# A change to a kernel

A Trainium2 kernel in raw Bass. Each change is traced through the code before it is run; then its result is given, and at the end why.

## The inputs

The reference program's inputs, by name, type and shape:

~~~text
L0_attn_x: float32 [4, 1024, 128]
L0_attn_norm_w: float32 [128]
L0_attn_norm_b: float32 [128]
L0_attn_W_in: float32 [256, 128]
L0_attn_b_in: float32 [256]
L0_attn_A: float32 [256, 16]
L0_attn_B_ssm: float32 [256, 16]
L0_attn_C_ssm: float32 [256, 16]
L0_attn_W_out: float32 [128, 256]
L0_attn_b_out: float32 [128]
L0_ffn_in_proj_w: float32 [384, 128]
L0_ffn_in_proj_b: float32 [384]
L0_ffn_out_proj_w: float32 [128, 128]
L0_ffn_out_proj_b: float32 [128]
L0_ffn_ln1_g: float32 [128]
L0_ffn_ln1_b: float32 [128]
L0_ffn_ln2_g: float32 [128]
L0_ffn_ln2_b: float32 [128]
L0_ffn_w_group: float32 [128, 4]
L0_ffn_b_group: float32 [4]
L0_ffn_w_expert: float32 [4, 128, 2]
L0_ffn_b_expert: float32 [4, 2]
L0_ffn_w1: float32 [8, 128, 256]
L0_ffn_b1: float32 [8, 256]
L0_ffn_w2: float32 [8, 256, 128]
L0_ffn_b2: float32 [8, 128]
L1_attn_W_kv_down: float32 [128, 128]
L1_attn_W_k_up: float32 [128, 128]
L1_attn_W_v_up: float32 [128, 128]
L1_attn_W_q: float32 [128, 128]
L1_attn_W_q_rope: float32 [128, 32]
L1_attn_W_k_rope: float32 [128, 32]
L1_attn_W_o: float32 [128, 128]
L1_ffn_ln1_w: float32 [128]
L1_ffn_ln1_b: float32 [128]
L1_ffn_w_qkv: float32 [128, 384]
L1_ffn_w_proj: float32 [128, 128]
L1_ffn_ln2_w: float32 [128]
L1_ffn_ln2_b: float32 [128]
L1_ffn_gate_w: float32 [128, 8]
L1_ffn_gate_b: float32 [8]
L1_ffn_w1: float32 [8, 128, 512]
L1_ffn_w2: float32 [8, 512, 128]
~~~

## The kernel

This version passes the check below. Parts that the changes do not touch are left out, as marked.

~~~python
from collections import namedtuple
from contextlib import ExitStack
import numpy as np
import concourse.bass as bass
from concourse import mybir
F32 = mybir.dt.float32
BF16 = mybir.dt.bfloat16
I32 = mybir.dt.int32
ACT = mybir.ActivationFunctionType
ALU = mybir.AluOpType
AX = mybir.AxisListType
B, S, D = 4, 1024, 128
NT = 32
H, HD = 16, 8
UNITS = B * H
PAIRS = UNITS // 2
NPB = 8
EPS = 1e-5
NEG = -1.0e30
AHEAD = 3
ETILES, GROUP = 15, 3
EGROUPS = ETILES // GROUP
SLOTS = 128 * ETILES
WXN, XS, HTN = 3, 3, 3
LEAD = 26
SIDE, PACE, AV_US = 2, 0.5, 1.0
Step = namedtuple("Step", "kind a banks n more")
class Gate:
    def __init__(self, e):
        self.e, self.met = e, {}
    def wait_ge(self, sem, n):
        if n > self.met.get(id(sem), 0):
            self.e.wait_ge(sem, n)
            self.met[id(sem)] = n
COST = {
    "ln_stats": (("DVE", 1.15),), "ln_rate": (("DVE", 1.25), ("POOL", 2.0)), "ln_out": (("POOL", 3.2),),
    "turned": (("PE", 1.1), ("ACT", 0.7)), "qk": (("PE", 0.95),), "qk_out": (("ACT", 1.35),),
    "qk_parts": (("POOL", 3.1), ("SP", 2.0), ("DMA", 2.3)), "rope": (("PE", 0.95),), "rope_mul": (("DVE", 0.7),),
    "rope_out": (("DVE", 0.7), ("ACT", 0.7)), "rope_parts": (("POOL", 3.1), ("SP", 3.8), ("DMA", 2.3)),
    "v": (("PE", 1.1),), "v_out": (("ACT", 1.2),), "max_cut": (("POOL", 1.0),),
    "send": (("PE", 0.25), ("ACT", 0.3), ("SP", 0.7), ("DMA", 2.2)), "os": (("ACT", 0.6),),
    "spread": (("SP", 3.2), ("DMA", 2.2)), "rate_in": (("SP", 0.7), ("DMA", 2.5)), "rate": (("DVE", 1.0),),
    "rate_out": (("SP", 0.7), ("DMA", 2.5)), "rate_back": (("SP", 0.7), ("DMA", 5.5)), "scale": (("POOL", 1.4),),
    "proj": (("PE", 1.1),), "proj_out": (("DVE", 1.2),), "affine": (("POOL", 4.8),), "after0": (("POOL", 7.1),),
    "residual": (("POOL", 2.4),), "logits": (("PE", 0.9), ("DVE", 0.3)), "first": (("DVE", 1.4),),
    "gate0": (("DVE", 1.6), ("ACT", 1.0)), "gate0_end": (("DVE", 1.7),), "gate1": (("DVE", 0.25),),
    "rank": (("PE", 0.9), ("DVE", 1.4)), "place": (("DVE", 1.1),), "whose": (("DVE", 1.1),),
    "scatter": (("POOL", 2.0), ("DMA", 3.5)), "wload": (("POOL", 1.0), ("DMA", 5.0)), "xload": (("SP", 0.7), ("DMA", 4.5)),
    "xturn": (("PE", 0.85), ("ACT", 0.7)), "up": (("PE", 1.1), ("ACT", 0.75)), "down": (("PE", 1.1), ("DVE", 0.3)),
    "ystore": (("SP", 0.7), ("DMA", 3.0)), "collect": (("POOL", 2.0), ("DMA", 4.0)), "add_moe": (("DVE", 2.6),),
    "store": (("DVE", 0.7), ("SP", 0.7)), "fetch": (("SP", 1.4), ("DMA", 3.0)),
}
LATER = 1.0e9
class Order:
    def __init__(self):
        self.steps, self.number, self.step_of = [], {}, {}
        self.uses, self.base = [0] * 8, 4
        self.total = {}
        self.at = {k: 0.0 for k in ("PE", "ACT", "DVE", "POOL", "SP")}
        self.free, self.end = [0.0] * 8, {}
    def do(self, kind, *a, banks=(), after=0.0, frees=True, **more):
        n = self.number.get(kind, 0) + 1
        self.number[kind] = n
        s = Step(kind, a, tuple(banks), n, more)
        self.steps.append(s)
        self.step_of[(kind,) + a] = s
        t = after
        for i, (engine, us) in enumerate(COST.get(kind, ())):
            t = max([t] + [self.free[k] for k, _ in banks if self.free[k] < LATER] if engine == "PE" else [t])
            t = self.spend(engine, t, us)
            if engine != "PE" and (i == 0 or COST[kind][i - 1][0] == "PE"):
                for k, _ in banks:
                    self.free[k] = t
        if not frees:
            for k, _ in banks:
                self.free[k] = LATER
        self.end[(kind,) + a] = t
        return t
    def spend(self, engine, t, us):
        if engine in self.at:
            t = self.at[engine] = max(self.at[engine], t + 0.1) + us
            return t
        return t + us
    def nth(self, kind, *a):
        return self.step_of[(kind,) + a].n
    def bank(self, k):
        self.uses[k] += 1
        return k, self.uses[k]
    def ring(self):
        return sorted(range(self.base, self.base + 3), key=lambda k: self.free[k])
    def misc(self, i=0):
        k = self.ring()[i]
        if self.free[k] >= LATER:
            raise RuntimeError("no bank")
        return self.bank(k)
    def holds(self):
        return any(self.free[k] >= LATER for k in range(self.base, self.base + 3))
    def count(self, name, by):
        self.total[name] = self.total.get(name, 0) + by
        return self.total[name]
class Layer:
    def __init__(self, number):
        self.number, self.causal = number, number == 1
        if self.causal:
            self.mains = [(kt, hh, qh, max(0, 128 * kt - 512 * qh)) for kt in range(8) for hh in range(2)
                          for qh in range(kt // 4, 2)]
            self.q_at, self.k_at = (slice(0, 3, 2), slice(1, 4, 2), slice(4, 5)), (slice(2, 4), slice(1, 5, 3), slice(0, 1))
            self.slots, self.scale = 6, 1.0 / float(np.sqrt(40.0))
        else:
            self.mains = [(kt, hh, qh, 0) for kt in range(8) for hh in (1, 0) for qh in range(2)]
            self.q_at, self.k_at = (slice(3, 6), slice(0, 2), slice(2, 3)), (slice(1, 4), slice(0, 5, 4), slice(5, 6))
            self.slots, self.scale = 16, 1.0 / float(np.sqrt(8.0))
        self.n2 = len(self.mains)
        self.tiles = self.n2 * PAIRS
    def slot(self, u):
        return u % 6 if self.causal else (u + 4 * self.number) % 16
LAYERS = [Layer(i) for i in range(3)]
def user_before(L, u):
    ly = LAYERS[L]
    if u >= ly.slots:
        return L, u - ly.slots
    s = ly.slot(u)
    if L == 0 or (L == 1 and s < 2):
        return None
    if L == 1:
        return 0, max(v for v in range(UNITS) if LAYERS[0].slot(v) // 4 + 2 == s)
    return 1, max(v for v in range(UNITS) if LAYERS[1].slot(v) == 2 + s // 4)
def order_of_work():
    P = Order()
# ... lines 130 to 132 left out
    def run(g):
        for _ in g:
            pass
    def chained(gens):
        gens, live = list(gens), []
        while gens or live:
            if gens:
                live.append(gens.pop(0))
            for _ in range(AHEAD):
                for g in list(live):
                    if next(g, live) is live:
                        live.remove(g)
                    yield 0.0
    def take(name):
        while name in locks:
            yield None
        locks.add(name)
    def ln(site, b, t=0.0):
        for half in range(2):
            t = P.do("ln_stats", site, b, half, after=t)
            yield t
        t = P.do("ln_rate", site, b, after=t)
        yield t
        for half in range(2):
            t = P.do("ln_out", site, b, half, after=t)
            yield t
    def turned(site, b, t=0.0):
        for i in range(2):
            t1 = P.do("turned", site, b, i, banks=(P.misc(),), after=t)
            yield t1 if i else t
    def ssm_in(b):
        yield from ln("s1", b)
        yield from ln("s2", b)
        yield 0.0
        yield from turned("s2", b)
    def next_scratch():
        mo["scratch"] = 1 - mo["scratch"]
        return mo["scratch"]
    def parts(kind, L, b, c, which, rows, copies, s, t):
        scratch_user[s] = ((b, s, P.count(("parts", b, s), 16 * copies)),)
        return P.do(kind + "_parts", L, b, c, which, slot=s, rows=rows, after=t)
    def qkv(L, b, t=0.0):
        ly = LAYERS[L]
# ... lines 176 to 205 left out
    def norm_qkv(L, b, t=0.0):
# ... lines 207 to 218 left out
    def project(site, b):
        L = int(site[1])
# ... lines 221 to 233 left out
    def dispatch(M, b, t):
        yield t
        k = P.misc()
        t = P.do("rank", M, b, banks=(k,), after=t, frees=False)
        yield t
        t = P.do("place", M, b, banks=(k,), after=t)
        yield t
        t = P.do("whose", M, b, after=t)
        for i in range(4):
            yield t - 0.5
            P.do("scatter", M, b, i, total=P.count(("scatter", b), 32), after=t)
    def experts(M, b):
        first = mo["tile"]
# ... lines 247 to 249 left out
        def xload(q, t=0.0):
            if q < EGROUPS:
                k = (first // GROUP + q) % XS
                here["x", q] = P.do("xload", M, b, q, slot=k, total=P.count(("xload", k), 16), after=t)
        def wload(j):
            if j < ETILES:
                k = j if last and j >= WXN else (first + j) % WXN
                t = here["down", j - WXN] if j >= WXN and not last else 0.0
                here["w", j] = P.do("wload", M, b, j, slot=k, total=P.count(("wload", k), 16), after=t)
        def up(j):
            here["up", j] = P.do("up", M, b, j, banks=(P.misc(),))
        def down(j):
            here["down", j] = P.do("down", M, b, j, banks=(P.misc(),))
            freed.append(j)
            if j % GROUP == GROUP - 1:
                k = P.step_of["xload", M, b, j // GROUP].more["slot"]
                t = P.do("ystore", M, b, j // GROUP, total=P.count(("ystore", k), 16), after=here["down", j])
                here["y", j // GROUP] = t
                xload(j // GROUP + 2, t)
        def xturn(q):
            if q < EGROUPS:
                here["turned", q] = P.do("xturn", M, b, q, banks=(P.misc(),), after=here["x", q])
# ... lines 272 to 313 left out
    def collect(M, b):
        t = max(P.end["ystore", M, b, q] for q in range(EGROUPS))
        for i in range(4):
            t1 = P.do("collect", M, b, i, total=P.count(("collect", b), 32), stored=[P.total["ystore", k] for k in range(XS)],
                      after=t)
            yield t1 - 4.0 if i < 3 else t1
# ... lines 320 to 342 left out
    def between(b):
        yield from take(b % 2)
        yield from project("p1", b)
        yield from norm_qkv(2, b, P.end["proj_out", "p1", b, 2 * b + 1])
# ... lines 347 to 366 left out
    def one_step(w):
        w[0] = next(w[2], LATER)
        holder[:] = [w] if P.holds() else []
        if w[0] == LATER:
            work.remove(w)
            ended.add(w[1])
    def beside(now):
        for w in holder or work[:SIDE]:
            if w[0] is None:
                one_step(w)
            if w in work and w[0] is not None and w[0] <= now:
                one_step(w)
                return True
        return False
    def finish(key):
        while key not in ended:
            beside(min(w[0] for w in holder or work[:SIDE] if w[0] is not None))
    main_bank, max_bank, tile_end, unit_end, sent, av_end = {}, {}, {}, {}, {}, {}
    units = [(ly.number, u + hh, qt) for ly in LAYERS for u in range(0, UNITS, 2) for qt in range(8) for hh in range(2)]
    halves = [(ly.number, t) for ly in LAYERS for t in range(0, ly.tiles, 2)]
    heads = [(ly.number, u) for ly in LAYERS for u in range(UNITS)]
    groups = [(ly.number, q) for ly in LAYERS for q in range(ly.tiles // 4)]
    thirds, take_units = 0, []
    for h in range(-LEAD, len(halves)):
        n = -(thirds // 3)
        thirds += 4 if h >= 0 and LAYERS[halves[h][0]].causal else 3
        n += thirds // 3
        take_units.append(units[thirds // 3 - n:thirds // 3])
    pair_end = {(L, t // LAYERS[L].n2): h for h, (L, t) in enumerate(halves)}
    to_fetch, to_cut, to_send, to_av, to_spread = list(heads), [], [], list(groups), []
    def fetch():
        L, u = to_fetch[0]
        ly = LAYERS[L]
        if u % H == 0:
            finish(("qkv", L, u // H))
        before = user_before(L, u)
        if before is not None:
            lb = LAYERS[before[0]]
            before = main_bank[before[0], lb.n2 * (before[1] // 2 + 1) - 1]
        n = 2 + 2 * (u < ly.slots) if not ly.causal else (8 if u % H < ly.slots else 4) + (u < ly.slots)
        P.do("fetch", L, u, before=before, total=P.count(("slot", ly.slot(u)), 16 * n),
             zero=P.count("zero", 1) if ly.causal and u >= ly.slots else 0)
        to_fetch.pop(0)
    def may_fetch(now):
        if not to_fetch:
            return False
        L, u = to_fetch[0]
        before = user_before(L, u)
        if u % H == 0 and ("qkv", L, u // H) not in ended:
            return False
        if before is not None:
            last = (before[0], LAYERS[before[0]].n2 * (before[1] // 2 + 1) - 1)
            if last not in tile_end or tile_end[last] > now:
                return False
        return True
    def cut():
        L, u = to_cut.pop(0)
        t = P.do("max_cut", L, u, bank=max_bank[L, u, 7], after=unit_end[L, u, 7])
        to_send.append((t, L, u))
    def send():
        t, L, u = to_send.pop(0)
        sent[L, u] = P.do("send", L, u, banks=(P.misc(),), total=P.count(("sent", u % 4), 16), after=t)
    def spread():
        t, L, pr = to_spread.pop(0)
        b = pr // 8
        if pr % 8 == 0 and (L, b) > (0, 1):
            finish(("W", L, b - 2) if b >= 2 else ("W", L - 1, b + 2))
        P.do("spread", L, pr, total=P.count(("spread", pr % 2), 80), after=t)
        if pr % 8 == 7:
            work.append([P.end["spread", L, pr], ("qkv", L + 1, b), (ffn0, between, ffn1)[L](b)])
    def av():
        L, gg = to_av.pop(0)
        per = LAYERS[L].n2 // 4
        t = max(tile_end[L, 4 * gg + i] for i in range(4))
        last = gg % per == per - 1
        bank = P.bank(3) if gg % per == 0 else P.step_of["av", L, gg - 1].banks[0]
        P.do("av", L, gg, banks=(bank,), done=0 if last else P.count("av", 1))
        if gg % per == 0:
            t = max(t, P.free[3])
        av_end[L, gg] = P.spend("PE", t, AV_US)
        if last:
            P.do("os", L, gg // per, banks=(bank,), after=av_end[L, gg])
            to_spread.append((P.end["os", L, gg // per], L, gg // per))
    def score(h):
        mains, us, L = (), [], None
        if 0 <= h < len(halves):
            L, t = halves[h]
            mains = [(t + i, P.bank(k)) for i, k in enumerate(P.ring()[0:2])]
            main_bank.update(((L, t), k) for t, k in mains)
        for a in take_units[h + LEAD]:
            k = 4 + 2 * (P.count("unit", 1) % 2)
            max_bank[a] = P.bank(k)
            us.append((a, max_bank[a]))
        P.do("score", h, L=L, mains=mains, units=us)
        pe = P.at["PE"]
        for i in range(2):
            for t, (k, _) in mains[i:i + 1]:
                ly = LAYERS[L]
                kt, hh, qh, c0 = ly.mains[t % ly.n2]
                if kt == 0:
                    pe = max(pe, sent[L, 2 * (t // ly.n2) + hh])
                pe = max(pe, P.free[k]) + (0.22 if not ly.causal else 0.3 + (512 - c0) / 2400)
                before = tile_group(L, t, NPB)
                ready = max(pe, av_end[before] if before is not None else 0.0)
                P.free[k] = tile_end[L, t] = P.spend("ACT", ready, 0.07 + (512 - c0) / 970)
            for (Lu, u, qt), (k, _) in us:
                n = 128 * (qt + 1) if LAYERS[Lu].causal else 1024
                pe = max(pe, P.free[k]) if i == 0 else pe
                pe += n / 4800 if LAYERS[Lu].causal else 0.02 if mains else 0.22
                if i == 1:
                    P.free[k] = unit_end[Lu, u, qt] = P.spend("DVE", pe, 0.15 + n / 950)
                    if qt == 7:
                        to_cut.append((Lu, u))
        P.at["PE"] = pe
    def tile_group(L, t, back):
        if t >= back:
            return L, (t - back) // 4
        return (L - 1, (LAYERS[L - 1].tiles + t - back) // 4) if L else None
    def can_score(h):
        t = [sorted(P.free[k] for k in range(3))[1]] if 0 <= h < len(halves) else [0.0]
        n = P.total.get("unit", 0)
        t += [P.free[4 + 2 * ((n + 1 + i) % 2)] for i, _ in enumerate(take_units[h + LEAD][:2])]
        return max(t)
    P.do("begin")
    run(chained(ssm_in(b) for b in range(B)))
# ... lines 492 to 499 left out
    P.base = 0
    P.free = [P.at["PE"]] * 8
# ... lines 502 to 539 left out
    P.main_bank = main_bank
    return P
M0, E0, M1 = 96, 104, 61
def build(nc, ins, out):
    P = order_of_work()
    steps, step_of = P.steps, P.step_of
    with ExitStack() as ctx:
        def sb(name, shape, dt=F32):
            return ctx.enter_context(nc.sbuf_tensor(name, shape, dt))
        def sem(name):
            return ctx.enter_context(nc.semaphore(name))
        X = sb("X", [128, NT, 128])
        Z = sb("Z", [128, NT, 128])
        W = sb("W", [128, 16, 128])
        ZT = sb("ZT", [128, 2048])
        VP = sb("VP", [128, NT, 168])
        PB = sb("PB", [128, NPB, 512])
        OS = sb("OS", [128, 2, 512])
        WT = sb("WT", [128, 2440])
        RK = sb("RK", [128, 12288])
        SC = sb("SC", [128, 2, 1280])
        YR = sb("YR", [64, 512])
        RP = sb("RP", [64, 2048])
        WX = sb("WX", [128, WXN, 1024])
        XSB = sb("XSB", [128, XS, 128 * GROUP])
        XT = sb("XT", [128, 2, 128 * GROUP])
        HT = sb("HT", [128, HTN, 512])
        identf = sb("identf", [128, 128])
        identb = sb("identb", [128, 128], BF16)
        maskb = sb("maskb", [128, 256], BF16)
# ... lines 570 to 576 left out
        halves = sb("halves", [128, 8])
# ... lines 578 to 582 left out
        OHB = sb("OHB", [128, 64], BF16)
        IX = sb("IX", [128, 8], I32)
        WI = sb("WI", [128, ETILES], I32)
        gb = sb("gb", [128, 20])
        DC = sb("DC", [128, 128])
        idx = sb("idx", [128, 8])
        rk = sb("rk", [128, 24])
        bank = [ctx.enter_context(nc.psum_tensor(f"bank{i}", [128, 512], F32))[:, :] for i in range(4)]
        unit = [ctx.enter_context(nc.psum_tensor(f"unit{i}", [128, 1024], F32)) for i in range(2)]
        bank += [unit[i // 2][:, 512 * (i % 2):512 * (i % 2) + 512] for i in range(4)]
        QD = nc.dram_tensor("q_parts", (B, 6, 128, 1024), BF16, kind="Internal").ap()
        KD = nc.dram_tensor("k_parts", (B, 6, 128, 1024), BF16, kind="Internal").ap()
        RQD = nc.dram_tensor("rq_parts", (B, 5, 32, 1024), BF16, kind="Internal").ap()
        XSD = [nc.dram_tensor("x_sorted%d" % b, (SLOTS, 128), F32, kind="Internal").ap() for b in range(B)]
        YSD = [nc.dram_tensor("y_sorted%d" % b, (SLOTS, 128), F32, kind="Internal").ap() for b in range(B)]
        DEN = nc.dram_tensor("sums", (B, 16, 1024), F32, kind="Internal").ap()
        REC = nc.dram_tensor("rates", (B, 16, 1024), F32, kind="Internal").ap()
        RKD = nc.dram_tensor("rk_parts", (B, 5, 32, 1024), BF16, kind="Internal").ap()
# ... lines 601 to 612 left out
        spread_sem = [sem("spread%d" % k) for k in range(2)]
# ... lines 614 to 624 left out
        VH = VP[:, :, 0:144].rearrange("p t (h c) -> p t h c", c=9)
        WL = WT[:, 576:1920]
        WF = WL[:, 896:1216]
        rp = (WL[:, 1216:1280], WL[:, 1280:1344])
        ZS, WS = RK[:, 0:4096], RK[:, 5632:9728].rearrange("p (t d) -> p t d", d=128)
# ... lines 630 to 641 left out
        LN_OF = {"s1": (X, Z), "s2": (Z, WS), "n0": (X, Z), "g0": (Z, Z), "a0": (Z, Z), "n1": (X, Z), "m2": (X, Z),
                 "n2": (Z, W), "g1": (Z, W)}
        TURN_OF = {"s2": (WS, 0), "n0": (Z, None), "g0": (Z, None), "n1": (Z, None),
                   "n2": (W, 24), "g1": (W, 26)}
        W2 = WT[:, 1920:2440]
        W_QKV = ((WT[:, 0:128], WT[:, 128:256], WT[:, 256:384]), (WL[:, 448:576], WF[:, 0:128], WF[:, 128:256]),
                 (W2[:, 0:128], W2[:, 128:256], W2[:, 256:384]))
        B_QK = ((cols[:, 4:5], cols[:, 5:6]), (cols[:, 6:7], cols[:, 6:7]), (cols[:, 6:7], cols[:, 6:7]))
        def slot(L, u, k, r0=0, r1=128):
            s, r = LAYERS[L].slot(u), 0
            o = 2048 * s + 512 * k
            if not LAYERS[L].causal:
                o, r = 4096 + 1024 * (s // 2) + 512 * k, 64 * (s % 2)
            return RK[r + r0:r + r1, o:o + 512].bitcast(BF16)
        def scratch(s, rows):
            return (SC[0:rows, s, 0:512], SC[0:rows, s, 512:1024].bitcast(BF16), SC[0:rows, s, 1024:1280].bitcast(BF16))
        def weights(k):
            return WX[:, k, :] if k < WXN else RK[:, 1024 * (k - WXN):1024 * (k - WXN) + 1024]
        def expert(s):
            nf, wx = (2, 4)[s.a[0]], weights(s.more["slot"])
            return (wx[:, 0:128 * nf], wx[:, 128 * nf:256 * nf], wx[:, 512:514], wx[:, 514:642])
        def toks(t, b):
            return t[:, 8 * (b % 2):8 * (b % 2) + 8, :] if t is W else t[:, 8 * b:8 * b + 8, :]
        def by_vector(site, b):
            return site in ("s1", "s2") or (site, b) in (("n0", 0), ("g1", B - 1))
        def heads_of(b):
            return toks(W, b).rearrange("p a b -> p (a b)")
        def rates_of(b):
            return ZT[:, 1024 * (b % 2):1024 * (b % 2) + 1024]
        def turned_cols(t, n=1):
            return ZT[:, 128 * (t % 16):128 * (t % 16) + 128 * n]
        def g3(i, k):
            return gs[:, i, 0:8 * k].rearrange("p (t k) -> p t k", k=k)
        def g1(i):
            return gs[:, i, 0:8]
        def wide(ap, k, n=8):
            return ap.unsqueeze(2).broadcast_to((128, n, k))
        def taken(g, uses):
            for k, n in uses:
                g.wait_ge(bank_free[k], n)
        def filled(g, uses):
            for k, n in uses:
                g.wait_ge(bank_full[k], n)
        def open_banks(g, uses):
            for k, n in uses:
                g.wait_ge(bank_free[k], n - 1)
        def av_ended(g, L, t):
            s = step_of["av", L, t // 4]
            if s.more["done"]:
                g.wait_ge(av_done, s.more["done"])
            else:
                filled(g, s.banks)
        def loaded(g, *names):
            for n in names:
                g.wait_ge(ld[n], 16)
        def after_w(g, L, b):
            if b >= 2 or L:
                site, v = L if b >= 2 else L - 1, b - 2 if b >= 2 else b + 2
                if site == 0:
                    g.wait_ge(moe_added, P.nth("add_moe", v))
                elif site == 1:
                    filled(g, step_of["turned", "n2", v, 1].banks)
                else:
                    g.wait_ge(stored, P.nth("store", v, 2 * v + 1))
        def sorted_t(M, b, j):
            x = step_of["xturn", M, b, j // GROUP]
            return XT[:, x.n % 2, 128 * (j % GROUP):128 * (j % GROUP) + 128]
        def prob(L, t):
            return PB[:, t % NPB, :]
        def tile_before(L, t, back):
            return (L, t - back) if t >= back else (L - 1, LAYERS[L - 1].tiles + t - back) if L else None
        def tensor(e):
            g = Gate(e)
            def main(L, t, use):
                ly, (k, n) = LAYERS[L], use
                kt, hh, qh, c0 = ly.mains[t % ly.n2]
                u = 2 * (t // ly.n2) + hh
                qs, ks = slice(512 * qh + c0, 512 * qh + 512), slice(128 * kt, 128 * kt + 128)
                diag = ly.causal and kt // 4 == qh
                if kt == 0:
                    g.wait_ge(sent_sem[u % 4], step_of["send", L, u].more["total"])
                g.wait_ge(bank_free[k], n - 1)
                if ly.causal:
                    e.matmul(bank[k][:, c0:512], slot(L, u, 1)[:, ks], slot(L, u, 0)[:, qs], start=True, stop=False)
                    p = e.matmul(bank[k][:, c0:512], slot(L, u, 3)[:, ks], slot(L, u, 2)[:, qs], start=False, stop=not diag)
                else:
                    p = e.matmul(bank[k][:, :], slot(L, u, 1, 0, 64)[:, ks], slot(L, u, 0, 0, 64)[:, qs], start=True, stop=True)
                if diag:
                    p = e.matmul(bank[k][:, c0:c0 + 128], identb[:, :], maskb[:, 128:256], start=False, stop=True)
                p.then_inc(bank_full[k], 1)
            def maximum(v, i, use):
                (L, u, qt), (k, n) = v, use
                ly, rows = LAYERS[L], 128 if LAYERS[L].causal else M1
                end = 128 * (qt + 1) if ly.causal else 1024
                c0, c1 = 512 * i, min(512 * i + 512, end)
                if c0 >= end:
                    return
                if qt == 0 and i == 0:
                    f = step_of["fetch", L, u].more
                    g.wait_ge(slot_sem[ly.slot(u)], f["total"])
                    g.wait_ge(zeroed, f["zero"])
                    loaded(g, "idb", "mask")
                if i == 0:
                    g.wait_ge(bank_free[k + 1], P.uses[k + 1])
                    g.wait_ge(bank_free[k], n - 1)
                diag = ly.causal and c1 == end
                p = e.matmul(unit[k // 2 - 2][:, c0:c1], slot(L, u, 0, 0, rows)[:, 128 * qt:128 * qt + 128],
                             slot(L, u, 1, 0, rows)[:, c0:c1], start=True, stop=not diag)
                if diag:
                    p = e.matmul(unit[k // 2 - 2][:, c1 - 128:c1], identb[:, :], maskb[:, 0:128], start=False, stop=True)
                if c1 == end:
                    p.then_inc(bank_full[k], 1)
            for s in steps:
# ... lines 755 to 768 left out
                elif kind == "ssm":
# ... lines 770 to 779 left out
                    p.then_inc(bank_full[k1], 1)
                    g.wait_ge(bank_free[k2], n2 - 1)
                    for i, rep in enumerate((a_rep, b_rep)):
                        for c in range(2):
# ... lines 784 to 806 left out
                elif kind == "fold":
                    (k, n), = s.banks
                    loaded(g, "w_l1")
                    g.wait_ge(bank_free[k], n - 1)
                    e.matmul(bank[k][:, 0:320], WL[:, 0:128], WL[:, 128:448], start=True, stop=True).then_inc(bank_full[k], 1)
                elif kind == "qk":
                    L, b, c, which = a
# ... lines 814 to 818 left out
                    g.wait_ge(bank_free[k], n - 1)
                    e.matmul(bank[k][:, :], W_QKV[L][which], turned_cols(4 * c, 4), start=True, stop=True).then_inc(bank_full[k], 1)
                elif kind == "rope":
                    L, b, c, i = a
                    (k, n), = s.banks
                    g.wait_ge(rope_w, 1)
                    g.wait_ge(bank_free[k], n - 1)
                    e.matmul(bank[k][0:64, :], rp[i], turned_cols(4 * c, 4), start=True, stop=True).then_inc(bank_full[k], 1)
                elif kind == "v":
                    L, b, c = a
# ... lines 829 to 834 left out
                elif kind == "score":
                    for i in range(2):
                        if s.a[0] % 2 == 0:
                            for t, use in s.more["mains"][i:i + 1]:
                                main(s.more["L"], t, use)
                            for v, use in s.more["units"]:
                                maximum(v, i, use)
                        else:
                            for v, use in s.more["units"]:
                                maximum(v, i, use)
                            for t, use in s.more["mains"][i:i + 1]:
                                main(s.more["L"], t, use)
                elif kind == "send":
# ... lines 848 to 851 left out
                    g.wait_ge(bank_free[k], n - 1)
                    e.transpose(bank[k][0:24, 0:64].bitcast(BF16), pts[:, 0:24], identb[:, :]).then_inc(bank_full[k], 1)
                elif kind == "av":
                    L, q = a
                    ly = LAYERS[L]
                    (k, n), = s.banks
                    g.wait_ge(pool_init, 1)
                    pr = 4 * q // ly.n2
                    taken(g, step_of["v_out", L, pr // 8, 2 * (pr // 8) + 1].banks)
                    taken(g, [P.main_bank[L, 4 * q + 3]])
                    g.wait_ge(bank_free[k], n - 1)
                    for t in range(4 * q, 4 * q + 4):
                        kt, hh, qh, c0 = ly.mains[t % ly.n2]
                        h, j = 2 * (pr % 8) + hh, 2 * hh + qh
                        p = e.matmul(bank[k][32 * j:32 * j + 32, c0:512], VP[:, 8 * (pr // 8) + kt, 9 * h:9 * h + 32],
                                     prob(L, t)[:, c0:512], start=(kt == 0), stop=(kt == (3 + 4 * qh if ly.causal else 7)))
                    p.then_inc(av_done if s.more["done"] else bank_full[k], 1)
                elif kind == "proj":
                    site, b, c = a
                    (k, n), = s.banks
                    wo = {"p0": WT[:, 384:512], "p1": WL[:, 640:768], "p2": W2[:, 384:512]}[site]
                    loaded(g, {"p0": "w_l0", "p1": "w_l1", "p2": "w_l2"}[site])
                    g.wait_ge(scaled, P.nth("scale", int(site[1]), b, c % 2))
                    g.wait_ge(bank_free[k], n - 1)
                    for j in range(4):
                        t = 4 * (c % 2) + j
                        p = e.matmul(bank[k][:, 128 * j:128 * j + 128], heads_of(b)[:, 128 * t:128 * t + 128], wo, start=True, stop=True)
                    p.then_inc(bank_full[k], 1)
                elif kind == "logits":
# ... lines 881 to 886 left out
                    for j in range(8):
                        p = e.matmul(bank[k][:, wd * j:wd * j + wd], turned_cols(8 * b + j), (WT, W2)[M][:, 512:512 + wd],
                                     start=True, stop=True)
                    p.then_inc(bank_full[k], 1)
                elif kind == "rank":
# ... lines 892 to 898 left out
                    for t in range(1, 8):
                        e.matmul(bank[k][:, 8 * t:64], ones, oh[:, 0:64 - 8 * t], start=False, stop=(t == 7))
                    e.matmul(bank[k][:, 64:128], ones, oh, start=True, stop=True).then_inc(bank_full[k], 1)
                elif kind == "xturn":
                    M, b, q = a
                    (k, n), = s.banks
                    x = step_of["xload", M, b, q].more
                    g.wait_ge(xloaded[x["slot"]], x["total"])
                    g.wait_ge(bank_free[k], n - 1)
                    for j in range(GROUP):
                        p = e.transpose(bank[k][:, 128 * j:128 * j + 128], XSB[:, x["slot"], 128 * j:128 * j + 128], identf[:, :])
                    p.then_inc(bank_full[k], 1)
                elif kind == "up":
                    M, b, j = a
                    (k, n), = s.banks
                    w = step_of["wload", M, b, j]
                    g.wait_ge(wloaded[w.more["slot"]], w.more["total"])
                    taken(g, step_of["xturn", M, b, j // GROUP].banks)
                    g.wait_ge(bank_free[k], n - 1)
# ... lines 918 to 931 left out
        def scalar(e):
            g = Gate(e)
            for s in steps:
# ... lines 935 to 996 left out
                elif kind == "send":
                    L, u = a
                    (k, n), = s.banks
                    g.wait_ge(sent_sem[u % 4], s.more["total"] - 16)
                    g.wait_ge(bank_full[k], n)
                    e.activation(nms[:, u % 4, :], bank[k][0:24, 0:64].bitcast(BF16), ACT.Copy).then_inc(bank_free[k], 1)
                elif kind == "score":
                    for t, (k, n) in s.more["mains"]:
                        L = s.more["L"]
# ... lines 1006 to 1009 left out
                        g.wait_ge(bank_full[k], n)
                        e.activation(prob(L, t)[:, c0:512], bank[k][:, c0:512], ACT.Exp, scale=LAYERS[L].scale).then_inc(bank_free[k], 1)
                elif kind == "os":
                    L, pr = a
                    (k, n), = s.banks
                    if pr >= 2 or L:
                        before = step_of["spread", L if pr >= 2 else L - 1, pr - 2 if pr >= 2 else PAIRS + pr - 2]
                        g.wait_ge(spread_sem[pr % 2], before.more["total"])
                    g.wait_ge(bank_full[k], n)
                    e.activation(OS[:, pr % 2, :], bank[k][:, :], ACT.Copy).then_inc(bank_free[k], 1)
                elif kind == "gate0":
                    b, = a
# ... lines 1022 to 1035 left out
                elif kind == "up":
# ... lines 1037 to 1043 left out
                    if M == 0:
                        g.wait_ge(wloaded[w.more["slot"]], w.more["total"])
                        e.activation(o[:, 0:128], bank[k][:, 0:128], ACT.Relu, bias=expert(w)[2][:, 0:1])
                        e.activation(o[:, 128:256], bank[k][:, 128:256], ACT.Relu, bias=expert(w)[2][:, 1:2]).then_inc(bank_free[k], 1)
                    else:
                        e.activation(o, bank[k][:, :], ACT.Gelu_apprx_tanh).then_inc(bank_free[k], 1)
        def vector(e):
            g = Gate(e)
            seq = [0]
            def tick(p):
                seq[0] += 1
                p.then_inc(v_seq, 1)
            def behind():
                g.wait_ge(v_seq, seq[0])
            for s in steps:
# ... lines 1059 to 1061 left out
                elif kind == "ln_stats":
# ... lines 1063 to 1077 left out
                    else:
                        g.wait_ge(ln_done, P.nth("ln_out", {"s2": "s1", "n2": "m2"}[site], b, 1))
                    for t in range(8 * b + 4 * half, 8 * b + 4 * half + 4):
                        p = e.bn_stats(st[:, t, :], src[:, t, :])
# ... lines 1082 to 1096 left out
                elif kind == "ssm":
                    (k2, n2), = s.banks[2:3]
                    g.wait_ge(bank_full[k2], n2)
                    e.tensor_scalar(bb[:, 0:1], bank[k2][:, 0:1], -1.0, None, ALU.mult).then_inc(ssm_bias, 1)
                    e.tensor_copy(bb[:, 1:2], bank[k2][:, 1:2]).then_inc(bank_free[k2], 1)
# ... lines 1102 to 1160 left out
                elif kind == "score":
                    for (L, u, qt), (k, n) in s.more["units"]:
# ... lines 1163 to 1165 left out
                        e.tensor_reduce(small[:, u % 4, qt:qt + 1], unit[k // 2 - 2][:, 0:128 * (qt + 1) if LAYERS[L].causal else 1024],
                                        AX.X, ALU.max, negate=True).then_inc(bank_free[k], 1)
                elif kind == "rate":
                    g.wait_ge(rate_in, 16 * s.n)
# ... lines 1170 to 1277 left out
                elif kind == "down":
# ... lines 1279 to 1283 left out
                    if M == 0:
                        g.wait_ge(wloaded[w.more["slot"]], w.more["total"])
                        e.tensor_tensor(o, bank[k][:, 0:128], expert(w)[3], ALU.add).then_inc(bank_free[k], 1)
                    else:
                        e.tensor_copy(o, bank[k][:, 0:128]).then_inc(bank_free[k], 1)
                elif kind == "add_moe":
                    b, = a
                    g.wait_ge(collected[b], step_of["collect", 0, b, 3].more["total"])
                    zs, ys = toks(Z, b), toks(W, b)
                    for t in range(8):
# ... lines 1294 to 1296 left out
                elif kind == "store":
                    b, c = a
                    xs = X[:, 4 * c:4 * c + 4, :]
                    g.wait_ge(residual, P.nth("residual", b))
                    g.wait_ge(collected[b], step_of["collect", 1, b, 3].more["total"])
                    e.tensor_tensor(xs, xs, toks(W, b)[:, 4 * (c % 2):4 * (c % 2) + 4, :], ALU.add).then_inc(stored, 1)
        def gpsimd(e):
            g = Gate(e)
            seq = [0]
            def tick(p):
                seq[0] += 1
                p.then_inc(g_seq, 1)
            def behind():
                g.wait_ge(g_seq, seq[0])
            tail = (pool_init, 1)
            for s in steps:
# ... lines 1313 to 1317 left out
                elif kind == "ln_rate":
# ... lines 1319 to 1323 left out
                    behind()
                    e.tensor_tensor(r, ve, halves[:, :], ALU.pow).then_inc(ln_rate, 1)
                    tail = (ln_rate, s.n)
                elif kind == "ssm":
# ... lines 1328 to 1450 left out
        def sync(e):
            g = Gate(e)
            n_out = 0
            for s in steps:
# ... lines 1455 to 1468 left out
                elif kind == "xload":
# ... lines 1470 to 1472 left out
                    if s.n > XS:
                        g.wait_ge(ystored[k], ystores[s.n - 1 - XS].more["total"])
                    e.dma_start(XSB[:, k, :].rearrange("p (j d) -> p j d", d=128),
                                XSD[b][r:r + 128 * GROUP, :].rearrange("(j p) d -> p j d", p=128)).then_inc(xloaded[k], 16)
# ... lines 1477 to 1483 left out
                elif kind == "fetch":
# ... lines 1485 to 1491 left out
                    if ly.causal:
# ... lines 1493 to 1496 left out
                        if h < ly.slots:
                            for k, src in enumerate((RQD[b, 0:3], RKD[b, 2:5], RQD[b, 2:5], RKD[b, 0:3])):
                                e.dma_start(slot(L, u, k, 0, 96), src).then_inc(slot_sem[t], 16)
                    else:
                        if u < ly.slots:
                            e.dma_start(slot(L, u, 0, 48, M1), ins["fill1"][0:M1 - 48, :]).then_inc(slot_sem[t], 16)
                            e.dma_start(slot(L, u, 1, 48, 64), ins["fill1"]).then_inc(slot_sem[t], 16)
                        e.dma_start(slot(L, u, 0, 0, 48), QD[b, :, rows, :]).then_inc(slot_sem[t], 16)
                        e.dma_start(slot(L, u, 1, 0, 48), KD[b, :, rows, :]).then_inc(slot_sem[t], 16)
                elif kind in ("qk_parts", "rope_parts"):
                    L, b, c, which = a
                    ly, t = LAYERS[L], s.more["slot"]
                    _, sp, low = scratch(t, s.more["rows"])
                    tc = slice(512 * (c % 2), 512 * (c % 2) + 512)
                    if kind == "qk_parts":
                        to = [((QD, KD)[which], 0, 128, (ly.q_at, ly.k_at)[which])]
                        g.wait_ge(qk_cut, s.n)
                    else:
                        to = [(RQD, 0, 32, ly.q_at), (RKD, 32, 32, ly.k_at)]
                        g.wait_ge(rope_cut, s.n)
                    for k, src in enumerate((sp[:, 0:512], sp[:, 512:1024], low)):
                        for dd, r0, nr, at in to:
                            o = dd[b, at[k], :, tc].rearrange("m p c -> p m c")
                            e.dma_start(o, src[r0:r0 + nr, :].unsqueeze(1).broadcast_to((nr, o.shape[1], 512))).then_inc(parts_sem[b][t], 16)
                elif kind == "spread":
                    L, pr = a
                    b, o = pr // 8, OS[:, pr % 2, :]
                    taken(g, step_of["os", L, pr].banks)
                    if pr % 8 == 0:
                        after_w(g, L, b)
                    for j in range(4):
                        h, qh = 2 * (pr % 8) + j // 2, j % 2
                        e.dma_start(heads_of(b)[8 * h:8 * h + 8, 512 * qh:512 * qh + 512], o[32 * j:32 * j + 8, :]).then_inc(spread_sem[pr % 2], 16)
                    e.dma_start(DEN[b, 2 * (pr % 8):2 * (pr % 8) + 2, :].rearrange("h (a q) -> (h a) q", a=2),
                                o[8:128:32, :]).then_inc(spread_sem[pr % 2], 16)
                elif kind == "rate_in":
                    L, b = a
                    for i in range(2):
                        g.wait_ge(spread_sem[i], step_of["spread", L, 8 * b + 6 + i].more["total"])
                    e.dma_start(DC[:, :], DEN[b].rearrange("h (a q) -> (h a) q", a=8)).then_inc(rate_in, 16)
                elif kind == "rate_out":
                    L, b = a
                    g.wait_ge(rate, s.n)
                    e.dma_start(REC[b].rearrange("h (a q) -> (h a) q", a=8), DC[:, :]).then_inc(rate_saved, 16)
                elif kind == "rate_back":
                    L, b = a
                    g.wait_ge(rate_saved, 16 * P.nth("rate_out", L, b))
                    e.dma_start(rates_of(b), REC[b].unsqueeze(1).broadcast_to((16, 8, 1024))).then_inc(rate_out, 16)
                elif kind == "send":
                    L, u = a
                    taken(g, s.banks)
                    r = M0 if LAYERS[L].causal else M1
                    e.dma_start(slot(L, u, 0, r, r + 3).rearrange("p (t c) -> p t c", t=8), nms[:, u % 4, :]).then_inc(sent_sem[u % 4], 16)
                elif kind == "store":
# ... lines 1551 to 1573 left out
def kernel(**I):
# ... lines 1575 to 1580 left out
    I = {k: _np.asarray(v) for k, v in I.items()}
    def chunks(a):
        n = a.shape[0] // 128
        return _np.concatenate([a[128 * c:128 * c + 128] for c in range(n)], axis=1)
    def rep4(a):
        z = _np.zeros((a.shape[0], 16), f32)
        return _np.concatenate([a, z] * 4, axis=1)
    def swap(a):
        return _np.concatenate([a[:, 16:32], a[:, 0:16]], axis=1)
# ... lines 1590 to 1598 left out
    rows = _np.stack([I["L0_attn_b_out"], I["L0_ffn_in_proj_b"][256:384], I["L0_ffn_out_proj_b"],
                      I["L0_ffn_ln1_g"], I["L0_ffn_ln1_b"], I["L0_ffn_ln2_g"], I["L0_ffn_ln2_b"]])
# ... lines 1601 to 1603 left out
    mask = _np.concatenate([m_max, m_main], axis=1).astype(ml_dtypes.bfloat16)
# ... lines 1605 to 1622 left out
    be = I["L0_ffn_b_expert"]
# ... lines 1624 to 1642 left out
    for name, a in arrays.items():
        a = _np.ascontiguousarray(a)
        feed[f"in_{name}"] = a
        aps[name] = nc.dram_tensor(f"in_{name}", a.shape, _mybir.dt.from_np(a.dtype), kind="ExternalInput").ap()
    out = nc.dram_tensor("out_0", (B * S, D), F32, kind="ExternalOutput").ap()
# ... lines 1648 to 1651 left out
~~~

## The check

Each version is built for the chip and then run in the instruction-level simulator with its race detector on. The run must end, and the outputs must be finite and agree with the reference within bounds. A version can fail by a data race, a semaphore race, a deadlock, NaN or inf, wrong values, a read of memory that it has not written, or a refusal by the build. The simulator fills memory that was never written with NaN and refuses most reads of bytes that still belong to an earlier tile.

## Change 1, to the kernel above

~~~diff
--- before.py
+++ after.py
@@ -23,7 +23,7 @@
 SLOTS = 128 * ETILES
 WXN, XS, HTN = 3, 3, 3
 LEAD = 26
-SIDE, PACE, AV_US = 2, 0.5, 1.0
+SIDE, PACE = 2, 0.5
 Step = namedtuple("Step", "kind a banks n more")
 class Gate:
     def __init__(self, e):
@@ -102,11 +102,13 @@
     def __init__(self, number):
         self.number, self.causal = number, number == 1
         if self.causal:
-            self.mains = [(kt, hh, qh, max(0, 128 * kt - 512 * qh)) for kt in range(8) for hh in range(2)
-                          for qh in range(kt // 4, 2)]
+            self.tiles_of = ((0, 1, 6, 7), (2, 3, 4, 5))
+            self.mains = [(kt, hh, qh, 128 * sum(q < kt for q in self.tiles_of[qh])) for kt in range(8) for hh in range(2)
+                          for qh in range(2) if kt <= self.tiles_of[qh][-1]]
             self.q_at, self.k_at = (slice(0, 3, 2), slice(1, 4, 2), slice(4, 5)), (slice(2, 4), slice(1, 5, 3), slice(0, 1))
             self.slots, self.scale = 6, 1.0 / float(np.sqrt(40.0))
         else:
+            self.tiles_of = ((0, 1, 2, 3), (4, 5, 6, 7))
             self.mains = [(kt, hh, qh, 0) for kt in range(8) for hh in (1, 0) for qh in range(2)]
             self.q_at, self.k_at = (slice(3, 6), slice(0, 2), slice(2, 3)), (slice(1, 4), slice(0, 5, 4), slice(5, 6))
             self.slots, self.scale = 16, 1.0 / float(np.sqrt(8.0))
@@ -386,12 +388,11 @@
     halves = [(ly.number, t) for ly in LAYERS for t in range(0, ly.tiles, 2)]
     heads = [(ly.number, u) for ly in LAYERS for u in range(UNITS)]
     groups = [(ly.number, q) for ly in LAYERS for q in range(ly.tiles // 4)]
-    thirds, take_units = 0, []
+    sevenths, take_units = 0, []
     for h in range(-LEAD, len(halves)):
-        n = -(thirds // 3)
-        thirds += 4 if h >= 0 and LAYERS[halves[h][0]].causal else 3
-        n += thirds // 3
-        take_units.append(units[thirds // 3 - n:thirds // 3])
+        n = sevenths // 7
+        sevenths += 8 if h >= 0 and LAYERS[halves[h][0]].causal else 7
+        take_units.append(units[n:sevenths // 7])
     pair_end = {(L, t // LAYERS[L].n2): h for h, (L, t) in enumerate(halves)}
     to_fetch, to_cut, to_send, to_av, to_spread = list(heads), [], [], list(groups), []
     def fetch():
@@ -431,7 +432,7 @@
         b = pr // 8
         if pr % 8 == 0 and (L, b) > (0, 1):
             finish(("W", L, b - 2) if b >= 2 else ("W", L - 1, b + 2))
-        P.do("spread", L, pr, total=P.count(("spread", pr % 2), 80), after=t)
+        P.do("spread", L, pr, total=P.count(("spread", pr % 2), 112 if L == 1 else 80), after=t)
         if pr % 8 == 7:
             work.append([P.end["spread", L, pr], ("qkv", L + 1, b), (ffn0, between, ffn1)[L](b)])
     def av():
@@ -443,7 +444,8 @@
         P.do("av", L, gg, banks=(bank,), done=0 if last else P.count("av", 1))
         if gg % per == 0:
             t = max(t, P.free[3])
-        av_end[L, gg] = P.spend("PE", t, AV_US)
+        widest = max(512 - LAYERS[L].mains[(4 * gg + i) % LAYERS[L].n2][3] for i in range(4))
+        av_end[L, gg] = P.spend("PE", t, 0.15 + widest / 600)
         if last:
             P.do("os", L, gg // per, banks=(bank,), after=av_end[L, gg])
             to_spread.append((P.end["os", L, gg // per], L, gg // per))
@@ -465,7 +467,7 @@
                 kt, hh, qh, c0 = ly.mains[t % ly.n2]
                 if kt == 0:
                     pe = max(pe, sent[L, 2 * (t // ly.n2) + hh])
-                pe = max(pe, P.free[k]) + (0.22 if not ly.causal else 0.3 + (512 - c0) / 2400)
+                pe = max(pe, P.free[k]) + (0.22 if not ly.causal else 0.12 + (512 - c0) / 1200)
                 before = tile_group(L, t, NPB)
                 ready = max(pe, av_end[before] if before is not None else 0.0)
                 P.free[k] = tile_end[L, t] = P.spend("ACT", ready, 0.07 + (512 - c0) / 970)
@@ -666,6 +668,12 @@
             return site in ("s1", "s2") or (site, b) in (("n0", 0), ("g1", B - 1))
         def heads_of(b):
             return toks(W, b).rearrange("p a b -> p (a b)")
+        def half_of(L, qh, rows):
+            if not LAYERS[L].causal:
+                return rows[:, 512 * qh:512 * qh + 512]
+            return rows[:, 256:768] if qh else rows.rearrange("p (a c) -> p a c", c=256)[:, 0:4:3, :]
+        def half_as(L, qh, rows):
+            return rows.rearrange("p (a c) -> p a c", c=256) if LAYERS[L].causal and not qh else rows
         def rates_of(b):
             return ZT[:, 1024 * (b % 2):1024 * (b % 2) + 1024]
         def turned_cols(t, n=1):
@@ -712,22 +720,34 @@
             return (L, t - back) if t >= back else (L - 1, LAYERS[L - 1].tiles + t - back) if L else None
         def tensor(e):
             g = Gate(e)
+            def pieces(qh, c0, *tensors):
+                def cut(t, o):
+                    if qh:
+                        return [t[:, c0:512] if o else t[:, 256 + c0:768]]
+                    if c0 >= 256:
+                        return [t[:, c0:512] if o else t[:, 512 + c0:1024]]
+                    if c0:
+                        return [t[:, c0:256], t[:, 256:512] if o else t[:, 768:1024]]
+                    return [t.rearrange("p (a c) -> p a c", c=256)[:, 0:2 if o else 4:1 if o else 3, :]]
+                return list(zip(*(cut(t, i == 0) for i, t in enumerate(tensors))))
             def main(L, t, use):
                 ly, (k, n) = LAYERS[L], use
                 kt, hh, qh, c0 = ly.mains[t % ly.n2]
                 u = 2 * (t // ly.n2) + hh
-                qs, ks = slice(512 * qh + c0, 512 * qh + 512), slice(128 * kt, 128 * kt + 128)
-                diag = ly.causal and kt // 4 == qh
+                ks, diag = slice(128 * kt, 128 * kt + 128), ly.causal and kt in ly.tiles_of[qh]
                 if kt == 0:
                     g.wait_ge(sent_sem[u % 4], step_of["send", L, u].more["total"])
                 g.wait_ge(bank_free[k], n - 1)
                 if ly.causal:
-                    e.matmul(bank[k][:, c0:512], slot(L, u, 1)[:, ks], slot(L, u, 0)[:, qs], start=True, stop=False)
-                    p = e.matmul(bank[k][:, c0:512], slot(L, u, 3)[:, ks], slot(L, u, 2)[:, qs], start=False, stop=not diag)
+                    for first, (o, q0, q2) in enumerate(pieces(qh, c0, bank[k], slot(L, u, 0), slot(L, u, 2))):
+                        mask = diag and not first
+                        e.matmul(o, slot(L, u, 1)[:, ks], q0, start=True, stop=False)
+                        p = e.matmul(o, slot(L, u, 3)[:, ks], q2, start=False, stop=not mask)
+                        if mask:
+                            p = e.matmul(bank[k][:, c0:c0 + 128], identb[:, :], maskb[:, 128:256], start=False, stop=True)
                 else:
-                    p = e.matmul(bank[k][:, :], slot(L, u, 1, 0, 64)[:, ks], slot(L, u, 0, 0, 64)[:, qs], start=True, stop=True)
-                if diag:
-                    p = e.matmul(bank[k][:, c0:c0 + 128], identb[:, :], maskb[:, 128:256], start=False, stop=True)
+                    p = e.matmul(bank[k][:, :], slot(L, u, 1, 0, 64)[:, ks], slot(L, u, 0, 0, 64)[:, 512 * qh:512 * qh + 512],
+                                 start=True, stop=True)
                 p.then_inc(bank_full[k], 1)
             def maximum(v, i, use):
                 (L, u, qt), (k, n) = v, use
@@ -864,7 +884,7 @@
                         kt, hh, qh, c0 = ly.mains[t % ly.n2]
                         h, j = 2 * (pr % 8) + hh, 2 * hh + qh
                         p = e.matmul(bank[k][32 * j:32 * j + 32, c0:512], VP[:, 8 * (pr // 8) + kt, 9 * h:9 * h + 32],
-                                     prob(L, t)[:, c0:512], start=(kt == 0), stop=(kt == (3 + 4 * qh if ly.causal else 7)))
+                                     prob(L, t)[:, c0:512], start=(kt == 0), stop=(kt == (ly.tiles_of[qh][-1] if ly.causal else 7)))
                     p.then_inc(av_done if s.more["done"] else bank_full[k], 1)
                 elif kind == "proj":
                     site, b, c = a
@@ -1524,11 +1544,18 @@
                     taken(g, step_of["os", L, pr].banks)
                     if pr % 8 == 0:
                         after_w(g, L, b)
+                    sums = DEN[b, 2 * (pr % 8):2 * (pr % 8) + 2, :]
                     for j in range(4):
                         h, qh = 2 * (pr % 8) + j // 2, j % 2
-                        e.dma_start(heads_of(b)[8 * h:8 * h + 8, 512 * qh:512 * qh + 512], o[32 * j:32 * j + 8, :]).then_inc(spread_sem[pr % 2], 16)
-                    e.dma_start(DEN[b, 2 * (pr % 8):2 * (pr % 8) + 2, :].rearrange("h (a q) -> (h a) q", a=2),
-                                o[8:128:32, :]).then_inc(spread_sem[pr % 2], 16)
+                        e.dma_start(half_of(L, qh, heads_of(b)[8 * h:8 * h + 8, :]),
+                                    half_as(L, qh, o[32 * j:32 * j + 8, :])).then_inc(spread_sem[pr % 2], 16)
+                    if LAYERS[L].causal:
+                        for h in range(2):
+                            for qh in range(2):
+                                r = 64 * h + 32 * qh + 8
+                                e.dma_start(half_of(L, qh, sums[h:h + 1, :]), half_as(L, qh, o[r:r + 1, :])).then_inc(spread_sem[pr % 2], 16)
+                    else:
+                        e.dma_start(sums.rearrange("h (a q) -> (h a) q", a=2), o[8:128:32, :]).then_inc(spread_sem[pr % 2], 16)
                 elif kind == "rate_in":
                     L, b = a
                     for i in range(2):
~~~

### Trace

1. The diff, hunk by hunk.
 - `AV_US` removed.
 - `Layer`: `tiles_of` added; causal `mains` rebuilt, which changes `n2`, `tiles` and `c0`.
 - `thirds` becomes `sevenths`, the rate at which `units` are taken.
 - `spread` step: its `total` counts 112 instead of 80 for L == 1.
 - `av` and `score`: estimated times only.
 - `half_of`, `half_as`: views splitting 1024 columns into two halves of 512.
 - `pieces` and `main`: PE writes to score banks 0..2, reads of `slot`, and the mask matmul.
 - `av`: its `stop` flag, bank 3.
 - sync `spread`: DMAs from `OS` to `W` and `DEN`, incrementing `spread_sem[pr % 2]`.

2. `mains` by hand. For kt 0..5 both qh pass (`kt <= 7`, `kt <= 5`), giving 4 tiles each, 24 in all. For kt 6 and 7 only qh 0 passes, giving 2 each, 4 in all. So n2 = 28, tiles = 896, 7 groups of 4 per pair, and group 6 is (6,0,0), (6,1,0), (7,0,0), (7,1,0). c0 for qh 0 is 0, 128, 256, 256, 256, 256, 256, 384; for qh 1 it is 0, 0, 0, 128, 256, 384. Since 896 % 8 = 0, `t % NPB` continues correctly into layer 2: tile 0 follows tile 888, slot 0 both times.

3. Does the unit count still come out? Layer 1 has 448 halves, and 448 * 8 / 7 = 512 units, while layers 0 and 2 have 512 halves at one unit each. The lead is 26 units at both edges of layer 1. A half takes 1 or 2 units, as `can_score` expects. The last slices run past the 1536 units and are empty. A pair is 14 halves and 16 units, so main and unit progress stay aligned. The remaining driver lines, 502 to 539, are left out. The printed part closes.

4. `AV_US` was read only in `av` among the printed lines, and that line now uses `widest`. It is a time estimate, so it only affects the order of steps and the banks they take.

5. `pieces`, causal. kt 0, qh 0: c0 = 0, output `[128, 2, 256]` over the whole bank, inputs `0:4:3` of four 256-blocks, that is columns 0..255 and 768..1023; shapes agree and 512 fp32 fill one bank. kt 1: two pieces, output 128:256 from columns 128:256, and 256:512 from 768:1024. kt 7: output 384:512 from 896:1024. qh 1, kt 5: output 384:512 from 640:768. All are the query tiles that `tiles_of` names. The stationary operand stays `ks`.

6. Can the second piece's `start=True` spoil the first? The Trainium skill (PSUM) states that `first_mm` clears the bits of the whole bank in the quadrants written, not the data. For kt 1 the first piece runs start, accumulate, then the mask with `stop=True` on 128:256, exactly its columns, before the second piece starts. No matmul returns to the first piece, so its data stand. Single-piece tiles keep their mask inside one group.

7. Mask places: kt 6 gives c0 = 256, local tile 2, which is query tile 6; kt 7 gives 384, query tile 7; qh 1 with kt 2 gives 0, query tile 2. Tiles kt 2..5 of qh 0 carry no mask, and queries 6 and 7 lie wholly after those keys. The mask algebra is right.

8. `av`: the first tile of each j has kt 0, c0 = 0, `start=True` in its own quadrant 32j. The last is kt 7 for qh 0 and kt 5 for qh 1, matching `tiles_of[qh][-1]`. The increment sits on the group's last matmul, and PE completes matmuls in order, so the group is whole when it fires.

9. `spread` data. For causal qh 0, `half_of` gives `[8, 2, 256]` on `heads_of(b)` and `half_as` gives `[8, 2, 256]` on `OS`; qh 1 gives `[8, 512]` on both sides. For the sums, r = 64h + 32qh + 8 = 32j + 8 with j = 2h + qh, the rows 8, 40, 72, 104 that `o[8:128:32]` named. Source and destination agree, and the four `DEN` writes are disjoint.

10. `spread` count. The question: does the step's total equal what the DMAs increment? The planner has `112 if L == 1 else 80`. In sync, `for j in range(4)` issues 4 DMAs of 16, that is 64. The causal branch loops `for h in range(2)` and `for qh in range(2)`, 4 more DMAs of 16, another 64. The sum is 128, against a counted 112. The other branch has 4 + 1 = 5 DMAs, 80, which agrees. So layer 1 is short by one DMA per spread.

11. Values: layer 0 leaves each `spread_sem` at 16 * 80 = 1280. Layer 1, pr 0 records total 1392, but its eight DMAs bring the semaphore to 1408. pr 2 records 1504 against a real 1536. By the eighth spread of a parity the shortfall is 128, a whole spread.

12. Who waits on it? In scalar `os`, for L 1, pr 2: `g.wait_ge(spread_sem[pr % 2], before.more["total"])` waits for 1392. Increments from any seven of the eight DMAs, or parts of all eight, reach 1392. The Trainium skill (DMA) states that the engines finish independently and completion is not FIFO per issuing engine, so issue order on SP gives no cure. The `Gate` only skips waits already met; it adds nothing.

13. Does some other line order the eighth DMA before that wait's consumer? After the wait, ACT waits on `bank_full` for the AV output, which depends on PE, not on this DMA. Then `e.activation(OS[:, pr % 2, :], ...)` overwrites all 128 rows, including row 104, which the eighth DMA reads. The printed lines hold no wait for this DMA's own full count before that overwrite. In `rate_in` the same short totals of pr 6 and 7 guard the read of `DEN`, so it too may precede the last sums.

14. Forecast. The rest of the regrouping holds up; the 112 against 128 is certain on every schedule that reaches layer 1. The first affected wait is `os` of layer 1, pair 2: different increments can meet it, and the eighth DMA's increment is unordered with it. That is a semaphore race; an `OS` data race follows from the same gap and is the second candidate. Wrong values come behind both, since the timing may let the DMA finish anyway.

Verdict before the run: it fails with a semaphore race (chance of passing: 3 in 100).

### Result

The version failed with a semaphore race.

~~~text
SemaphoreRace: Activation (I-21796) waits for semaphore $191 spread0 >= 1392, which can be met by SP (I-36573) (incremented it to 1296), SP (I-36574) (incremented it to 1312), SP (I-36575) (incremented it to 1328), SP (I-36576) (incremented it to 1344), SP (I-36577) (incremented it to 1360), SP (I-36578) (incremented it to 1376), SP (I-36579) (incremented it to 1392) and also by SP (I-36574) (incremented it to 1312), SP (I-36575) (incremented it to 1328), SP (I-36576) (incremented it to 1344), SP (I-36577) (incremented it to 1360), SP (I-36578) (incremented it to 1376), SP (I-36579) (incremented it to 1392), SP (I-36580) (incremented it to 1408): on hardware the wait may pass after either.
~~~

## Trying a fix

Step 10 found it: the planner counts 112, the causal branch increments 128. The message's `spread0 >= 1392` can be met by I-36573 to I-36579 or I-36574 to I-36580, any seven of eight DMAs. The total must count all eight; every wait reads that total.

~~~diff
--- before.py
+++ after.py
@@ -433,5 +433,5 @@
         if pr % 8 == 0 and (L, b) > (0, 1):
             finish(("W", L, b - 2) if b >= 2 else ("W", L - 1, b + 2))
-        P.do("spread", L, pr, total=P.count(("spread", pr % 2), 112 if L == 1 else 80), after=t)
+        P.do("spread", L, pr, total=P.count(("spread", pr % 2), 128 if L == 1 else 80), after=t)
         if pr % 8 == 7:
             work.append([P.end["spread", L, pr], ("qkv", L + 1, b), (ffn0, between, ffn1)[L](b)])
~~~

With 128 counted, pair 0 of layer 1 ends at 1280 + 128 = 1408, so `os` needs every increment before it overwrites `OS`, and `rate_in` likewise before it reads `DEN`. Layer 2 starts from the true total. No wait exceeds what is issued, so no deadlock comes from the count. The remaining risk is a second fault in the regrouped columns or left-out driver lines that the early stop hid; the views and PSUM pieces agree by hand. Chance of passing: 88 in 100.

The patched version passed the check.

The pass confirms that the count of 128 removes the race and that no second fault shows in the simulator; it was not run on a chip. The patch cures the fault: later waits now cover all eight DMAs before `OS` is overwritten or `DEN` is read, with no order beyond that need. The change stays whole. No printed line needs the same mending, and the regrouping hunks were not tested one by one. Only the waits of `os` and `rate_in` on `spread_sem` are printed, so for waits in the left-out lines the words "every wait" and "no wait" of the try rest on the pass.

## Why change 1 failed

When several DMAs in flight share one semaphore, a wait for a count of their increments is safe only if each increment it leaves uncounted is ordered after the wait or after the increments it counts; the last sum DMA had neither order. The Trainium skill (DMA) supplies the reason: engines finish independently, and only the full count says that the data landed. Before the change, 4 + 1 DMAs matched the planned 80. A chip can be harmed: `e.activation(OS[:, pr % 2, :], ...)` may overwrite rows still being read.

The trace in hindsight. The forecast was right. Step 10 decided it, with steps 11 and 12 carrying the count to the wait of `os` for pair 2. The `OS` overwrite and the early `rate_in` read named in step 13 follow from the same short total, and the patched version closes both by changing that total alone. The regrouping checked in steps 2 to 9 stands unchanged in it. Step 3 leaned on driver lines 502 to 539, which are left out; the pass supports it in the simulator.

To carry over. When a change alters how many DMAs increment a semaphore, multiply out the increments of every branch and compare them with the planned total that later waits use.
